# Attention-to-FFN hand-over, reuse of the first q/k buffers, reordered output projection and a software-pipelined second layer norm

A Trainium2 kernel in raw Bass, reviewed for correctness before it was run.

## The reference

~~~python
import numpy as np
import jax
import jax.numpy as jnp
def _softmax(x, axis=-1):
    return jax.nn.softmax(x, axis=axis)
def _gelu(x):
    return jax.nn.gelu(x, approximate=True)
def _silu(x):
    return jax.nn.silu(x)
def _sigmoid(x):
    return jax.nn.sigmoid(x)
def _layernorm(x, axis=-1, eps=1e-05):
    m = jnp.mean(x, axis=axis, keepdims=True)
    v = jnp.var(x, axis=axis, keepdims=True)
    return (x - m) / jnp.sqrt(v + eps)
def _scatter_add(tgt, idx, src, axis=0):
    return tgt.at[idx].add(src)
def _segment_sum(src, seg, n):
    return jax.ops.segment_sum(src, seg, n)
kernel_name = 'mk_seq_postln_d1_jaxref_r8_bc5ac0'
def setup_inputs(seed: int=0):
    np.random.seed(seed)
    _w = jnp.asarray
    def _L0_attn_setup():
        import jax, jax.numpy as jnp
        import numpy as np
        B, S, E, H = (2, 256, 512, 32)
        D = E // H
        ROPE_BASE = 10000.0
        MASK_VAL = -66504.0
        def _rope(x, cos, sin):
            x1, x2 = jnp.split(x, 2, axis=-1)
            return jnp.concatenate([x1 * cos - x2 * sin, x2 * cos + x1 * sin], axis=-1)
        key = jax.random.key(seed)
        k1, k2, k3, k4, k5 = jax.random.split(key, 5)
        return {'hidden_states': jax.random.normal(k1, (B, S, E), dtype=jnp.float32), 'qkv_w': jax.random.normal(k2, (E, 3 * E), dtype=jnp.float32) * 0.02, 'qkv_b': jax.random.normal(k3, (3 * E,), dtype=jnp.float32) * 0.02, 'out_w': jax.random.normal(k4, (E, E), dtype=jnp.float32) * 0.02, 'out_b': jax.random.normal(k5, (E,), dtype=jnp.float32) * 0.02}
    _L0_attn_in = _L0_attn_setup()
    def _L0_ffn_setup():
        import jax, jax.numpy as jnp
        import numpy as np
        NUM_EXPERTS = 8
        RANK = 32
        ALPHA = 16.0
        TOP_K = 2
        TEMPERATURE = 1.0
        GAMMA = 0.5
        SOFT_TOPK_TEMP = 0.5
        N_GRAM = 2
        EPS = 1e-06
        key = jax.random.key(seed)
        ks = jax.random.split(key, 6)
        d_in, d_out = (512, 512)
        Bsz, T = (4, 256)
        x = jax.random.normal(ks[0], (Bsz, T, d_in), dtype=jnp.float32)
        W = jax.random.normal(ks[1], (d_out, d_in), dtype=jnp.float32) / np.sqrt(d_in)
        b = jax.random.normal(ks[2], (d_out,), dtype=jnp.float32) * 0.01
        A = jax.random.normal(ks[3], (d_in, RANK), dtype=jnp.float32) / np.sqrt(d_in)
        Bmat = jax.random.normal(ks[4], (RANK, d_out), dtype=jnp.float32) * 0.01
        LiMEs = jax.random.normal(ks[5], (NUM_EXPERTS, RANK), dtype=jnp.float32) * 0.1
        return {'x': x, 'W': W, 'b': b, 'A': A, 'Bmat': Bmat, 'LiMEs': LiMEs}
    _L0_ffn_in = _L0_ffn_setup()
    _d = {'L0_attn_hidden_states': _L0_attn_in['hidden_states'], 'L0_attn_qkv_w': _L0_attn_in['qkv_w'], 'L0_attn_qkv_b': _L0_attn_in['qkv_b'], 'L0_attn_out_w': _L0_attn_in['out_w'], 'L0_attn_out_b': _L0_attn_in['out_b'], 'L0_ffn_W': _L0_ffn_in['W'], 'L0_ffn_b': _L0_ffn_in['b'], 'L0_ffn_A': _L0_ffn_in['A'], 'L0_ffn_Bmat': _L0_ffn_in['Bmat'], 'L0_ffn_LiMEs': _L0_ffn_in['LiMEs']}
    _x0 = _d['L0_attn_hidden_states']
    _d['L0_attn_hidden_states'] = jax.random.normal(jax.random.fold_in(jax.random.key(seed), 1), (2, 1024, 512), dtype=_x0.dtype)
    del _x0
    return _d
def reference(L0_attn_hidden_states, L0_attn_qkv_w, L0_attn_qkv_b, L0_attn_out_w, L0_attn_out_b, L0_ffn_W, L0_ffn_b, L0_ffn_A, L0_ffn_Bmat, L0_ffn_LiMEs):
    def _L0_attn_ref(hidden_states, qkv_w, qkv_b, out_w, out_b):
        import jax, jax.numpy as jnp
        import numpy as np
        B, S, E, H = (2, 256, 512, 32)
        D = E // H
        ROPE_BASE = 10000.0
        MASK_VAL = -66504.0
        def _rope(x, cos, sin):
            x1, x2 = jnp.split(x, 2, axis=-1)
            return jnp.concatenate([x1 * cos - x2 * sin, x2 * cos + x1 * sin], axis=-1)
        b, s, e = hidden_states.shape
        qkv = hidden_states @ qkv_w + qkv_b
        q, k, v = jnp.split(qkv, 3, axis=-1)
        q = q.reshape(b, s, H, D)
        k = k.reshape(b, s, H, D)
        v = v.reshape(b, s, H, D)
        half = D // 2
        inv_freq = 1.0 / ROPE_BASE ** (jnp.arange(0, half, dtype=jnp.float32) / half)
        ang = jnp.arange(s, dtype=jnp.float32)[:, None] * inv_freq[None, :]
        cos = jnp.cos(ang)[None, :, None, :]
        sin = jnp.sin(ang)[None, :, None, :]
        q = _rope(q, cos, sin)
        k = _rope(k, cos, sin)
        scale = 1.0 / jnp.sqrt(jnp.asarray(D, dtype=hidden_states.dtype))
        scores = jnp.einsum('bqhd,bkhd->bhqk', q, k) * scale
        causal = jnp.tril(jnp.ones((s, s), dtype=scores.dtype))
        scores = scores + (1.0 - causal) * MASK_VAL
        probs = jax.nn.softmax(scores, axis=-1)
        ctx = jnp.einsum('bhqk,bkhd->bqhd', probs, v).reshape(b, s, e)
        return ctx @ out_w + out_b
    def _L0_ffn_ref(x, W, b, A, Bmat, LiMEs):
        import jax, jax.numpy as jnp
        import numpy as np
        NUM_EXPERTS = 8
        RANK = 32
        ALPHA = 16.0
        TOP_K = 2
        TEMPERATURE = 1.0
        GAMMA = 0.5
        SOFT_TOPK_TEMP = 0.5
        N_GRAM = 2
        EPS = 1e-06
        Bsz, T, d_in = x.shape
        E = LiMEs.shape[0]
        scaling = ALPHA / RANK
        H = jnp.einsum('btd,od->bto', x, W) + b
        z = jnp.einsum('btd,dr->btr', x, A)
        anchors = jnp.arange(N_GRAM - 1, T, N_GRAM)
        H_slice = H[:, anchors, :E]
        delta_slice = jnp.einsum('bar,er->bae', z[:, anchors], LiMEs)
        H_scale = jnp.maximum(jnp.max(jnp.abs(H_slice)), EPS)
        d_scale = jnp.maximum(jnp.max(jnp.abs(delta_slice)), EPS)
        logits = ((1.0 - GAMMA) * (H_slice / H_scale) + GAMMA * (delta_slice / d_scale)) / TEMPERATURE
        probs = jax.nn.softmax(logits, axis=-1)
        topk_vals, _ = jax.lax.top_k(probs, TOP_K)
        thresh = topk_vals[..., -1:]
        mask = jax.nn.sigmoid((probs - thresh) / SOFT_TOPK_TEMP)
        weights = probs * mask
        weights = weights / (jnp.sum(weights, axis=-1, keepdims=True) + 1e-09)
        weights_full = jnp.repeat(weights, N_GRAM, axis=1)
        p_mix = jnp.einsum('bte,er->btr', weights_full, LiMEs)
        delta = jnp.einsum('btr,ro->bto', z * p_mix, Bmat) * scaling
        return H + delta
    x = L0_attn_hidden_states
    x = _layernorm(x + _L0_attn_ref(x, L0_attn_qkv_w, L0_attn_qkv_b, L0_attn_out_w, L0_attn_out_b), axis=-1)
    x = _layernorm(x + _L0_ffn_ref(x, L0_ffn_W, L0_ffn_b, L0_ffn_A, L0_ffn_Bmat, L0_ffn_LiMEs), axis=-1)
    return x
_drawn_inputs = setup_inputs
def setup_inputs(seed=0):
    import zlib
    import numpy as np
    out = dict(_drawn_inputs(seed))
    spreads = {}
    factors = {'L0_attn_qkv_w': 3.565,
     'L0_attn_qkv_b': 6.16,
     'L0_attn_out_w': 3.141,
     'L0_attn_out_b': 2.971,
     'L0_ffn_b': 8.0,
     'L0_ffn_A': 8.0,
     'L0_ffn_Bmat': 8.0,
     'L0_ffn_LiMEs': 8.0}
    for name, (base, spread) in spreads.items():
        noise = np.random.default_rng([zlib.crc32(name.encode()), seed]).standard_normal(out[name].shape)
        drawn = base * np.exp(spread * noise) if base else spread * noise
        out[name] = jnp.asarray(drawn.astype(out[name].dtype))
    for name, factor in factors.items():
        out[name] = (out[name] * factor).astype(out[name].dtype)
    return out
~~~

## The kernel before

This version passed the check below.

Parts that the change does not touch are left out, as marked.

~~~python
import concourse.bass as bass
from concourse import mybir
from contextlib import ExitStack
F32, F32R, BF16 = mybir.dt.float32, mybir.dt.float32r, mybir.dt.bfloat16
ALU, ACT, AX = mybir.AluOpType, mybir.ActivationFunctionType, mybir.AxisListType
RMAX = bass.bass_isa.ReduceOp.max
P = 128
BATCH, SEQ, EMB, HEADS = 2, 1024, 512, 32
TOKENS = BATCH * SEQ
DIM = EMB // HEADS
HALF = DIM // 2
KT = EMB // P
HG = 4
GROUPS = BATCH * HEADS // HG
CHUNK = 512
PARTS = 3
ROWS = 6 * DIM
MASK = -66504.0
SCALE = DIM ** -0.5
LN_EPS = 1e-5
TILES = SEQ // P
RING = 3
EXPERTS, RANK = 8, 32
SCALING = 16.0 / RANK
GAMMA = 0.5
FFN = EMB + RANK
FH = FFN // 2
RC = 2 * P
RCHUNKS = TOKENS // RC
STEPS = [(j, h) for j in range(TILES) for h in range(2) if 512 * (h + 1) > P * j]
NS = len(STEPS)
MSTEPS = [(7, 0), (4, 1), (7, 1), (5, 1), (6, 0), (6, 1), (0, 0), (5, 0), (2, 0), (4, 0), (3, 0), (1, 0)]
LEAD = 7
LAG = 2
PRING = 4
M_STEP = NS - LEAD + 1
LAST_0 = max(s for s, (j, h) in enumerate(STEPS) if h == 0)
DIAG = [s for s, (j, h) in enumerate(STEPS) if P * j >= 512 * h]
Q_PARTS = [0, 0, 0, 1, 1, 2]
K_PARTS = [0, 1, 2, 0, 1, 0]
# ... lines 41 to 43 left out
def load_q(sp, qk_scratch, g, q_dst, k_dst, loaded):
# ... lines 45 to 48 left out
    for lo, n in ((0, 3), (3, 2), (5, 1)):
        src = ks[g, 0:n, :, :].rearrange("o a (r h) t -> (o a r) h t", h=HG)
        sp.dma_start(k_dst[DIM * lo:DIM * (lo + n), :, :], src).then_inc(loaded, 16)
def load_chunk(sp, early, ctx_scratch, recip_scratch, b, ts, p):
    for blk in range(KT):
        src = ctx_scratch[bass.ds(b * 8 + 2 * blk, 2), :, :, ts]
        sp.dma_start(early.ctx_raw[p][:, blk, :], src.rearrange("o h d t -> (o h d) t")).then_inc(early.c_loaded[p], 16)
        src = recip_scratch[bass.ds(b * 8 + 2 * blk, 2), :, ts].rearrange("o h t -> (o h) t")
        sp.dma_start(early.recip_b[p][:, blk, :], src.unsqueeze(1).to_broadcast([8, DIM, RC])).then_inc(early.c_loaded[p], 16)
def by_batch(scratch):
    return scratch.rearrange("(b g) h t -> b (g h t)", b=BATCH).rearrange("b (p f) -> p b f", p=P)
class Early:
    def __init__(self, nc, ctx):
        sb = lambda n, s, d=F32: ctx.enter_context(nc.sbuf_tensor(n, s, d))
        sem = lambda n: ctx.enter_context(nc.semaphore(n))
        self.wts = [(sb(f"{n}_hi", [P, KT, w], F32R), sb(f"{n}_lo", [P, KT, w], F32R)) for n, w in (("o", EMB), ("f", FFN))]
        self.w_raw = [sb("o_raw", [P, KT, EMB]), sb("f_raw", [P, KT, FFN])]
        chunks = [w[:, :, :].rearrange("p k e -> p (k e)")[:, 0:2 * KT * RC].rearrange("p (c k t) -> p c k t", c=2, k=KT)
                  for w in self.w_raw]
        self.ctx_raw, self.recip_b = ([c[:, i] for i in range(2)] for c in chunks)
        self.sums, self.recips = sb("sums", [P, BATCH, SEQ * HEADS // P]), sb("recips", [P, BATCH, SEQ * HEADS // P])
        self.c_loaded = [sem(f"c_loaded{i}") for i in range(2)]
        self.sums_in, self.recip_done, self.recip_out = sem("sums_in"), sem("recip_done"), sem("recip_out")
def project_block(nc, t, qk_scratch, v_all, first, consts):
    ident, mask = consts
    xT, wqkv, bqk, bv, cos, sin2 = t["xT"], t["wqkv"], t["bqk"], t["bv"], t["cos"], t["sin2"]
    with ExitStack() as ctx:
        sb = lambda n, s, d=F32: ctx.enter_context(nc.sbuf_tensor(n, s, d))
        sem = lambda n: ctx.enter_context(nc.semaphore(n))
# ... lines 78 to 93 left out
        pair_ps = [ctx.enter_context(nc.psum_tensor(f"pair_ps{i}", [P, 2, 512], F32)) for i in range(2)]
        v_ps = [ctx.enter_context(nc.psum_tensor(f"v_ps{i}", [P, 512], F32)) for i in range(2)]
# ... lines 96 to 110 left out
        STORES = 2 * PARTS * 16
        X_TURN = 2
        PIECES = [(0, 256), (256, 512), (512, 1024), (1024, 1536)]
        PIECE_ORDER = [0, 1, 3, 2]
# ... lines 115 to 118 left out
        def _(sp):
            def load_w(i):
                sp.dma_start(raw_piece(i), wqkv[:, :, PIECES[i][0]:PIECES[i][1]]).then_inc(w_loaded[i], 16)
            load_w(0)
            sp.dma_start(x_raw[:, 0:KT // 2, :], xT[:, 0:KT // 2, 0:CHUNK]).then_inc(x_head_loaded, 16)
            sp.dma_start(x_raw[:, KT // 2:, :], xT[:, KT // 2:, 0:CHUNK]).then_inc(x_loaded, 16)
            load_w(1)
            sp.dma_start(qk_bias[:, :], bqk).then_inc(tables_loaded, 16)
# ... lines 127 to 132 left out
            with sp.Fori(0, BATCH) as b:
                for c in range(2):
# ... lines 135 to 138 left out
                    nxt = (2 * b + 1) * CHUNK if c == 0 else (2 - 2 * b) * CHUNK
                    sp.dma_start(x_raw[:, :, :], xT[:, :, bass.ds(nxt, CHUNK)]).then_inc(x_loaded, 16)
                    for p in range(4):
                        m = 8 * b + 4 * c + p
# ... lines 143 to 149 left out
            for i in range(2):
                sp.wait_ge(stored[i], STORES * 4 + 1)
            sp.wait_ge(w_lo_done, 4)
            load_q(sp, qk_scratch, slice(0, 1), *first)
            for i in range(2):
                sp.wait_ge(stored[i], STORES * 4 * BATCH + 1)
            sp.wait_ge(x_loaded, 16 * 5)
        @block.scalar
        def _(act):
# ... lines 159 to 165 left out
            act.wait_ge(x_head_loaded, 16)
            act.activation(x_hi[0][:, 0:KT // 2, :], x_raw[:, 0:KT // 2, :], ACT.Copy).then_inc(x_head_hi, 1)
            act.wait_ge(x_loaded, 16)
            act.activation(x_hi[0][:, KT // 2:, :], x_raw[:, KT // 2:, :], ACT.Copy).then_inc(x_hi_done, 1)
            for i in PIECE_ORDER[1:]:
                split_w(i)
            act.wait_ge(tables_loaded, 64)
            with act.Fori(0, BATCH) as b:
                for c in range(2):
                    for p in range(5):
# ... lines 176 to 187 left out
                        if p < 4:
                            act.wait_ge(rot_done, m + 1)
                            act.wait_ge(stored[p % 2], STORES * (4 * b + 2 * c + p // 2) + 1)
                            act.activation(parts[p % 2][:, 0], rotated[p % 2][:, :, :], ACT.Copy).then_inc(hi_done, 1)
                        if p == X_TURN:
                            act.wait_ge(x_loaded, 16 * (2 * b + c) + 32)
                            act.activation(x_hi[1 - c][:, :, :], x_raw[:, :, :], ACT.Copy).then_inc(x_hi_done, 1)
        @block.vector
        def _(dve):
# ... lines 197 to 203 left out
            split_w(0)
            for wait, ks in ((x_head_hi, slice(0, KT // 2)), (x_hi_done, slice(KT // 2, KT))):
                dve.wait_ge(wait, 1)
                last = dve.tensor_tensor(x_lo[0][:, ks, :], x_raw[:, ks, :], x_hi[0][:, ks, :].bitcast(F32), ALU.subtract)
# ... lines 208 to 245 left out
        def _(pool):
            pool.memset(ident[:, :], 0.0).then_inc(const_set, 1)
            pool.wait_ge(const_set, 1)
            pool.affine_select(out=ident[:, :], in_=ident[:, :], compare_op=ALU.not_equal, fill=1.0, base=0,
# ... lines 250 to 292 left out
def attention_block(nc, t, qk_scratch, v_all, ctx_scratch, sum_scratch, recip_scratch, first, consts, early):
    with ExitStack() as ctx:
        sb = lambda n, s, d=F32: ctx.enter_context(nc.sbuf_tensor(n, s, d))
        sem = lambda n: ctx.enter_context(nc.semaphore(n))
        NR = ROWS + PARTS
        ident, mask = consts
        q_sb = [first[0]] + [sb(f"q_sb{i}", [P, HG, SEQ], BF16) for i in range(1, RING)]
        k_sb = [first[1]] + [sb(f"k_sb{i}", [P, HG, SEQ], BF16) for i in range(1, RING)]
        v_sb = [sb(f"v_sb{i}", [P, TILES, HG, 32]) for i in range(RING)]
        probs = [sb(f"probs{i}", [P, HG, 512]) for i in range(PRING)]
        ctx_sb = [sb(f"ctx_sb{i}", [P, SEQ]) for i in range(RING)]
        scratch = [sb(f"scratch{i}", [P, 512], BF16) for i in range(3)]
        mx_a = [sb(f"mx_a{i}", [P, HG, TILES]) for i in range(RING)]
        mx_b = sb("mx_b", [P, HG, TILES // 2])
        neg = sb("neg", [32, P])
        neg_rest = sb("neg_rest", [32, P])
        m_parts = [sb(f"m_parts{i}", [32, PARTS, P], BF16) for i in range(RING)]
        wts, w_raw = early.wts, early.w_raw
        st_ps = [ctx.enter_context(nc.psum_tensor(f"st_ps{i}", [P, 512], F32)) for i in range(3)]
        mx_ps = [ctx.enter_context(nc.psum_tensor(f"mx_ps{i}", [P, 512], F32)) for i in range(3)]
        o_ps = ctx.enter_context(nc.psum_tensor("o_ps", [P, 2, 512], F32))
        loaded = [first[2]] + [sem(f"loaded{i}") for i in range(1, RING)]
        m_row = [sem(f"m_row{i}") for i in range(RING)]
        ctx_stored = [sem(f"ctx_stored{i}") for i in range(RING)]
        st_done, exp_done, mask_done, pv_done = sem("st_done"), sem("exp_done"), sem("mask_done"), sem("pv_done")
        mx_done, max_done, comb_done = sem("mx_done"), sem("max_done"), sem("comb_done")
        m_split, m_rest = sem("m_split"), sem("m_rest")
        v_staged, evac_done, const_done = sem("v_staged"), sem("evac_done"), sem("const_done")
        dve_gate, pool_gate = sem("dve_gate"), sem("pool_gate")
        fw_loaded, fw_hi, fw_lo = sem("fw_loaded"), sem("fw_hi"), sem("fw_lo")
        block = ctx.enter_context(nc.Block())
        LOADS = 9 * 16
        STORES = 5 * 16
        G0, G1 = 1, 13
        def turns(eng, body, first, last):
            for g in range(first, G0):
                body(g, g % RING, g // RING, lambda d, g=g: 0 <= g + d < GROUPS)
            with eng.Fori(0, (G1 - G0) // RING) as it:
                for g in range(G0, G0 + RING):
# ... lines 332 to 351 left out
        def _(sp):
            def body(g, r, k, on):
# ... lines 354 to 361 left out
                if on(-1):
                    slot = (r - 1) % RING
                    sp.wait_ge(evac_done, 2 * g)
                    for h in range(HG):
                        sp.dma_start(ctx_scratch[span(g - 1), h, :, :].rearrange("o d t -> (o d) t"),
                                     ctx_sb[slot][32 * h:32 * h + DIM, :]).then_inc(ctx_stored[slot], 16)
                    sp.dma_start(sum_scratch[span(g - 1), :, :].rearrange("o h t -> (o h) t"),
                                 ctx_sb[slot][DIM:P:32, :]).then_inc(ctx_stored[slot], 16)
                if on(1):
                    slot = (r + 1) % RING
                    sp.wait_ge(m_split, g + 2)
                    for part in range(PARTS):
                        sp.dma_start(q_sb[slot][ROWS + part:ROWS + part + 1, :, :].rearrange("o h (i q) -> o (h i) q", q=P),
                                     m_parts[slot][:, part, :]).then_inc(m_row[slot], 16)
                if isinstance(g, int) and g == GROUPS - 2:
                    for slot in range(RING):
                        sp.wait_ge(ctx_stored[slot], STORES * len(range(slot, GROUPS // BATCH, RING)) + 1)
                    sp.dma_start(early.sums[:, 0, :], by_batch(sum_scratch)[:, 0, :]).then_inc(early.sums_in, 16)
                if isinstance(g, int) and g == GROUPS - 1:
                    sp.wait_ge(early.recip_done, 1)
                    sp.dma_start(by_batch(recip_scratch)[:, 0, :], early.recips[:, 0, :]).then_inc(early.recip_out, 16)
                    sp.wait_ge(early.recip_out, 16)
                    sp.wait_ge(fw_lo, 2)
                    for p in range(2):
                        load_chunk(sp, early, ctx_scratch, recip_scratch, 0, slice(RC * p, RC * p + RC), p)
            turns(sp, body, -2, GROUPS + 1)
            for slot in range(RING):
                sp.wait_ge(ctx_stored[slot], STORES * len(range(slot, GROUPS, RING)) + 1)
        @block.gpsimd
        def _(pool):
            for i in range(RING):
                pool.memset(k_sb[i][ROWS:ROWS + PARTS, :, :], 1.0).then_inc(const_done, 1)
                pool.wait_ge(const_done, 2 * i + 1)
                pool.memset(v_sb[i][:, :, :, DIM:32], 1.0).then_inc(const_done, 1)
# ... lines 396 to 400 left out
            def body(g, r, k, on):
                for s in range(NS):
# ... lines 403 to 415 left out
                    if s == M_STEP + 1 and on(1):
# ... lines 417 to 420 left out
                        pool.sem_inc(pool_gate, 1)
                        pool.tensor_copy(m_parts[slot][:, 0, :], neg[:, :]).then_inc(m_rest, 1)
                        pool.wait_ge(m_rest, 3 * g + 4)
                        pool.tensor_tensor(neg_rest[:, :], neg[:, :], m_parts[slot][:, 0, :], ALU.subtract).then_inc(m_rest, 1)
                        pool.wait_ge(m_rest, 3 * g + 5)
                        pool.sem_inc(pool_gate, 1)
                        pool.tensor_copy(m_parts[slot][:, 1, :], neg_rest[:, :]).then_inc(m_rest, 1)
                        pool.wait_ge(m_rest, 3 * g + 6)
                        pool.tensor_tensor(m_parts[slot][:, 2, :], neg_rest[:, :], m_parts[slot][:, 1, :],
# ... lines 430 to 432 left out
        def _(act):
# ... lines 434 to 436 left out
            for i, (hi, lo) in enumerate(wts):
                act.activation(hi[:, :, :], w_raw[i][:, :, :], ACT.Copy).then_inc(fw_hi, 1)
            def body(g, r, k, on):
                for s in range(NS):
                    if s == LAG and on(-1):
                        act.wait_ge(pv_done, NS * g)
                        act.activation(ctx_sb[(r - 1) % RING][:, 512:], o_ps[:, 1, :], ACT.Copy).then_inc(evac_done, 1)
                    if s == NS - 1 and on(0):
                        act.wait_ge(pv_done, NS * g + (LAST_0 + 1))
                        if not (isinstance(g, int) and g < RING):
                            act.wait_ge(ctx_stored[r], STORES * k + 1)
                        act.activation(ctx_sb[r][:, 0:512], o_ps[:, 0, :], ACT.Copy).then_inc(evac_done, 1)
                    if on(0):
                        lo, hi = q_range(s)
# ... lines 451 to 459 left out
        def _(dve):
# ... lines 461 to 490 left out
            turns(dve, body, -2, GROUPS - 1)
            dve.wait_ge(early.sums_in, 16)
            dve.reciprocal(early.recips[:, 0, :], early.sums[:, 0, :]).then_inc(early.recip_done, 1)
        @block.tensor
        def _(pe):
            def score(g, r, s, h):
# ... lines 497 to 501 left out
                pe.matmul(bank[:, 0:hi - lo], k_sb[r][0:NR, h, P * j:P * j + P], q_sb[r][0:NR, h, lo:hi],
                          start=True, stop=True).then_inc(st_done, 1)
            def maxima(slot, unit, bank, ms, h):
                i, half = MSTEPS[ms]
                lo, hi = 512 * half, min(P * (i + 1), 512 * (half + 1))
                if not (isinstance(unit, int) and unit < 3):
                    pe.wait_ge(max_done, unit - 2)
                pe.matmul(mx_ps[bank][:, 0:hi - lo], q_sb[slot][0:ROWS, h, P * i:P * i + P],
                          k_sb[slot][0:ROWS, h, lo:hi], start=True, stop=True).then_inc(mx_done, 1)
            def values(g, r, s):
                j, half = STEPS[s]
# ... lines 513 to 517 left out
                if s in DIAG:
                    pe.wait_ge(mask_done, 4 * len(DIAG) * g + 4 * (DIAG.index(s) + 1))
                else:
                    pe.wait_ge(exp_done, 4 * NS * g + 4 * (s + 1))
# ... lines 522 to 526 left out
            def body(g, r, k, on):
                for s in range(NS):
# ... lines 529 to 535 left out
                    if s == M_STEP and on(1):
# ... lines 537 to 539 left out
                        pe.transpose(mx_ps[bank][0:32, 0:P], mx_a[(r + 1) % RING][:, :, :].rearrange("p h i -> p (h i)"),
                                     ident[:, :]).then_inc(mx_done, 1)
                    for h in range(HG):
                        if on(0):
                            score(g, r, s, h)
                        if on(d):
                            maxima((r + d) % RING, mx_unit(g, s, h), mx_bank(g, r, s, h), ms, h)
                    if s >= LAG and on(0):
                        values(g, r, s - LAG)
                    if s < LAG and on(-1):
                        values(g - 1, (r - 1) % RING, s - LAG + NS)
            turns(pe, body, -2, GROUPS + 1)
def ffn_block(nc, t, v_all, ctx_scratch, sum_scratch, recip_scratch, ident, early, out):
    (o_hi, o_lo), (f_hi, f_lo) = early.wts
    ctx_raw, recip_b, c_loaded = early.ctx_raw, early.recip_b, early.c_loaded
    with ExitStack() as ctx:
        sb = lambda n, s, d=F32: ctx.enter_context(nc.sbuf_tensor(n, s, d))
        sem = lambda n: ctx.enter_context(nc.semaphore(n))
        two = lambda n, s, d=F32: [sb(f"{n}{i}", s, d) for i in range(2)]
        x_rows, x_bias = two("x_rows", [P, 2, EMB]), two("x_bias", [P, 2, EMB])
        ctx_n = sb("ctx_n", [P, KT, 2, P])
        ctx_hi, ctx_lo = two("ctx_hi", [P, KT, 2, P], F32R), two("ctx_lo", [P, KT, 2, P], F32R)
        y_sb, n1 = two("y_sb", [P, 2, EMB]), two("n1", [P, 2, EMB])
        n1_bias = two("n1_bias", [P, 2, EMB])
        nt_hi, nt_lo = two("nt_hi", [P, KT, P], F32R), two("nt_lo", [P, KT, P], F32R)
        res = v_all[:, :, :, :].rearrange("p g j f -> p (g j f)").rearrange("p (c a e) -> p c a e", c=RCHUNKS, a=2)
        z_sb = sb("z_sb", [P, RCHUNKS, 2, RANK])
        h_sl = sb("h_sl", [P, RCHUNKS, EXPERTS])
        o_bias, f_bias = sb("o_bias", [P, EMB]), sb("f_bias", [P, EMB])
        lm = sb("lm", [P, EXPERTS, RANK])
        b_raw = sb("b_raw", [3 * RANK, EMB])
        b_parts = sb("b_parts", [3 * RANK, EMB], F32R)
        eps = sb("eps", [P, 1])
        bn, mv = sb("bn", [P, 2, 6]), sb("mv", [P, 2, 2])
        std, rstd, shift = sb("std", [P, 2]), sb("rstd", [P, 2]), sb("shift", [P, 2])
        z_lm = sb("z_lm", [P, EXPERTS, RANK])
        lm_diag = sb("lm_diag", [RCHUNKS * EXPERTS, RCHUNKS * RANK])
        weight_t = sb("weight_t", [RCHUNKS * EXPERTS, P])
        route = lambda n: sb(n, [P, RCHUNKS, EXPERTS])
# ... lines 579 to 584 left out
        a_ps = [ctx.enter_context(nc.psum_tensor(f"a_ps{i}", [P, 512], F32)) for i in range(2)]
        t_ps = [ctx.enter_context(nc.psum_tensor(f"t_ps{i}", [P, 512], F32)) for i in range(2)]
        f_ps = [ctx.enter_context(nc.psum_tensor(f"f_ps{i}", [P, 2, 512], F32)) for i in range(2)]
# ... lines 588 to 598 left out
        wt_done, wt_copied, mix_done = sem("wt_done"), sem("wt_copied"), sem("mix_done")
        zh_done, zp_ready, zt_done, zpt_done = sem("zh_done"), sem("zp_ready"), sem("zt_done"), sem("zpt_done")
        b_hi, b_ready = sem("b_hi"), sem("b_ready")
        d_done, dve_gate = sem("d_done"), sem("dve_gate3")
        out_stored = [sem(f"out_stored{i}") for i in range(2)]
        block = ctx.enter_context(nc.Block())
        CL = (2 * KT + 1) * 16
        T0, T1 = 1, RCHUNKS - 1
        def turns(eng, body):
            for c in range(-1, T0):
                body(c, c % 2, c // 2, lambda d, c=c: 0 <= c + d < RCHUNKS)
            with eng.Fori(0, (T1 - T0) // 2) as it:
                for c in (T0, T0 + 1):
# ... lines 612 to 614 left out
        span = lambda c, n=1: slice(c, c + n) if isinstance(c, int) else bass.ds(c, n)
        def d_bank(i):
            return a_ps[i][:, :] if i < 2 else f_ps[i - 2][:, 0, :]
        @block.sync
        def _(sp):
            def load_x(c, p):
                sp.dma_start(x_rows[p][:, :, :], t["x"][span(c), :, :].rearrange("o p (a e) -> (o p) a e", a=2))\
                    .then_inc(c_loaded[p], 16)
            def load(b, v):
                for p in range(2):
                    c = RCHUNKS // BATCH * b + 2 * v + p
                    sp.wait_ge(cn_done, c + 1)
                    sp.wait_ge(xb_done, c + 1)
                    lo = 2 * RC * v + RC * p
# ... lines 629 to 631 left out
            load_x(0, 0)
            sp.dma_start(o_bias[:, :], t["bo"].partition_broadcast(P)).then_inc(biases_in, 16)
            sp.dma_start(f_bias[:, :], t["bf"].partition_broadcast(P)).then_inc(biases_in, 16)
            sp.dma_start(lm[:, :, :], t["limes"].partition_broadcast(P).rearrange("p (e r) -> p e r", e=EXPERTS))\
                .then_inc(biases_in, 16)
            load_x(1, 1)
            sp.dma_start(early.sums[:, 1, :], by_batch(sum_scratch)[:, 1, :]).then_inc(early.sums_in, 16)
            load(0, 1)
            sp.wait_ge(early.recip_done, 2)
            sp.dma_start(by_batch(recip_scratch)[:, 1, :], early.recips[:, 1, :]).then_inc(early.recip_out, 16)
            for i in range(3):
                sp.dma_start(b_raw[RANK * i:RANK * i + RANK, :], t["bmat"]).then_inc(consts_in, 16)
            sp.wait_ge(early.recip_out, 32)
            with sp.Fori(0, RCHUNKS // BATCH // 2) as v:
                load(1, v)
# ... lines 647 to 650 left out
            with sp.Fori(0, RCHUNKS // 2) as it:
                for p in range(2):
                    sp.wait_ge(n1_done, 4 * it + (2 * RCHUNKS + 2 * p + 2))
                    sp.dma_start(out[bass.ds(2 * it + p, 1), :, :].rearrange("o p (a e) -> (o p) a e", a=2), n1[p][:, :, :])\
                        .then_inc(out_stored[p], 16)
# ... lines 656 to 658 left out
        def _(pool):
            pool.sem_inc(xb_done, 2)
            pool.memset(lm_diag[:, :], 0.0).then_inc(diag_zero, 1)
            pool.wait_ge(biases_in, 48)
            def body(c, p, k, on):
                if on(1):
                    q = 1 - p
                    pool.wait_ge(c_loaded[q], CL * (k + ((p + 1) // 2 + 1)))
                    if on(-1):
                        pool.wait_ge(y_done, 2 * c)
                    for a in range(2):
                        ins = pool.tensor_tensor(x_bias[q][:, a, :], x_rows[q][:, a, :], o_bias[:, :], ALU.add)
                    ins.then_inc(xb_done, 1)
                if on(0):
# ... lines 673 to 681 left out
        def _(act):
            for i in range(2):
                act.sem_inc(out_stored[i], 1)
            def normalise(c, p, rows):
                act.wait_ge(mv_done, 2 * c + 2)
                act.wait_ge(eps_set, 1)
                act.activation(std[:, :], mv[:, :, 1], ACT.Sqrt, bias=eps[:, 0:1]).then_inc(std_done, 1)
                act.wait_ge(shift_done, c + 1)
                for a in range(2):
                    act.activation(n1[p][:, a, :], rows(a), ACT.Identity, scale=rstd[:, a:a + 1],
                                   bias=shift[:, a:a + 1]).then_inc(n1_done, 1)
            def body(c, p, k, on):
# ... lines 694 to 698 left out
                if on(1):
                    act.wait_ge(cn_done, c + 4)
                    act.activation(ctx_hi[1 - p][:, :, :, :], ctx_n[:, :, :, :], ACT.Copy).then_inc(ch_done, 1)
                if on(0):
                    normalise(c, p, lambda a: y_sb[p][:, a, :])
            turns(act, body)
            act.wait_ge(consts_in, 48)
            act.activation(b_parts[:, :], b_raw[:, :], ACT.Copy).then_inc(b_hi, 1)
            act.wait_ge(e_in, 1)
            act.activation(prob[:, :, :], logits[:, :, :], ACT.Exp, scale=GAMMA).then_inc(e_out, 1)
            act.wait_ge(e_in, 2)
            act.activation(gate[:, :, :], logits[:, :, :], ACT.Exp, scale=-2.0).then_inc(e_out, 1)
            act.wait_ge(e_in, 3)
            for i in (0, 2):
                act.activation(zp_parts[:, :, i, :], zp[:, :, :], ACT.Copy).then_inc(zh_done, 1)
            for i in range(RCHUNKS // 2):
                act.wait_ge(zt_done, i + 1)
                act.activation(zpt[:, 4 * i:4 * i + 4, :], t_ps[i % 2][0:3 * RANK, :].rearrange("p (j q) -> p j q", j=4),
                               ACT.Copy).then_inc(zpt_done, 1)
            with act.Fori(0, RCHUNKS // 2) as it:
                for p in range(2):
                    act.wait_ge(out_stored[p], 16 * it + 1)
                    normalise(2 * it + (RCHUNKS + p), p, lambda a: d_bank(2 * p + a))
        @block.vector
        def _(dve):
            links = [0]
            def link(ins):
                links[0] += 1
                ins.then_inc(chain, 1)
                dve.wait_ge(chain, links[0])
            dve.sem_inc(cn_done, 2)
            dve.sem_inc(r_done, 18)
            dve.memset(eps[:, :], LN_EPS).then_inc(eps_set, 1)
            def statistics(c):
                for a in range(2):
                    dve.wait_ge(bn_done, 2 * c + (a + 1))
                    dve.sem_inc(dve_gate, 1)
                    dve.bn_aggr(mv[:, a, :], bn[:, a, :]).then_inc(mv_done, 1)
                dve.wait_ge(std_done, c + 1)
                dve.reciprocal(rstd[:, :], std[:, :]).then_inc(rstd_done, 1)
                dve.wait_ge(rstd_done, c + 1)
                dve.scalar_tensor_tensor(out=shift[:, :], in0=mv[:, :, 0], scalar=-1.0, in1=rstd[:, :], op0=ALU.mult,
                                         op1=ALU.mult).then_inc(shift_done, 1)
            def body(c, p, k, on):
                if on(-1):
# ... lines 744 to 747 left out
                if on(1):
                    q = 1 - p
                    dve.wait_ge(c_loaded[q], CL * (k + ((p + 1) // 2 + 1)))
                    if on(0):
                        dve.wait_ge(cl_done, c + 1)
                    dve.tensor_tensor(ctx_n[:, :, :, :].rearrange("p k a t -> p k t a"),
                                      ctx_raw[q][:, :, :].rearrange("p k (t a) -> p k t a", a=2),
                                      recip_b[q][:, :, :].rearrange("p k (t a) -> p k t a", a=2), ALU.mult)\
                        .then_inc(cn_done, 1)
                    if isinstance(c, int) and c == 0:
                        dve.wait_ge(early.sums_in, 32)
                        dve.reciprocal(early.recips[:, 1, :], early.sums[:, 1, :]).then_inc(early.recip_done, 1)
                    dve.wait_ge(ch_done, c + 2)
                    dve.tensor_tensor(ctx_lo[q][:, :, :, :], ctx_n[:, :, :, :], ctx_hi[q][:, :, :, :].bitcast(F32),
                                      ALU.subtract).then_inc(cl_done, 1)
                if on(0):
                    dve.wait_ge(xb_done, c + 3)
                    for a in range(2):
                        dve.wait_ge(a_done, 2 * c + (a + 1))
                        dve.tensor_tensor(y_sb[p][:, a, :], a_ps[a][:, :], x_bias[p][:, a, :], ALU.add).then_inc(y_done, 1)
                        dve.wait_ge(y_done, 2 * c + (a + 1))
                        dve.bn_stats(bn[:, a, :], y_sb[p][:, a, :]).then_inc(bn_done, 1)
                    statistics(c)
                if isinstance(c, int) and c == RCHUNKS:
                    dve.wait_ge(b_hi, 1)
                    dve.tensor_tensor(b_parts[2 * RANK:, :], b_raw[2 * RANK:, :], b_parts[2 * RANK:, :].bitcast(F32),
                                      ALU.subtract).then_inc(b_ready, 1)
                if on(-1):
                    q = 1 - p
                    dve.wait_ge(nb_done, c)
                    for a in range(2):
                        dve.wait_ge(f_done, 2 * c + (a - 1))
                        o = res[:, span(c - 1), a, :].rearrange("p o e -> p (o e)")
                        dve.tensor_tensor(o[:, 0:FH], f_ps[a][:, 0, 0:FH], n1_bias[q][:, a, 0:FH], ALU.add).then_inc(r_done, 1)
                        dve.tensor_tensor(o[:, FH:EMB], f_ps[a][:, 1, 0:EMB - FH], n1_bias[q][:, a, FH:EMB],
                                          ALU.add).then_inc(r_done, 1)
                        dve.tensor_copy(z_sb[:, span(c - 1), a, :].rearrange("p o e -> p (o e)"),
                                        f_ps[a][:, 1, EMB - FH:FH]).then_inc(r_done, 1)
                    dve.tensor_tensor(h_sl[:, span(c - 1), :].rearrange("p o e -> p (o e)"), f_ps[1][:, 0, 0:EXPERTS],
                                      f_bias[:, 0:EXPERTS], ALU.add).then_inc(r_done, 1)
# ... lines 788 to 794 left out
            dve.wait_ge(r_done, 9 * RCHUNKS + 18)
            dve.tensor_reduce(peak[:, 0:1], h_sl[:, :, :], AX.XY, ALU.max, apply_absolute_value=True).then_inc(peak_done, 1)
            dve.tensor_reduce(peak[:, 1:2], d_sl[:, :, :], AX.XY, ALU.max, apply_absolute_value=True).then_inc(peak_done, 1)
            dve.wait_ge(reduced, 1)
            link(dve.tensor_scalar(coef[:, :], peak_all[:, :], 1e-6, None, ALU.max))
# ... lines 800 to 830 left out
                                               op0=ALU.mult, op1=ALU.mult)
            ins.then_inc(e_in, 1)
            dve.wait_ge(e_in, 3)
            dve.wait_ge(zh_done, 1)
            dve.tensor_tensor(zp_parts[:, :, 1, :], zp[:, :, :], zp_parts[:, :, 0, :].bitcast(F32), ALU.subtract)\
                .then_inc(zp_ready, 1)
            with dve.Fori(0, RCHUNKS // 2) as it:
                for p in range(2):
                    for a in range(2):
                        dve.wait_ge(d_done, 4 * it + (2 * p + a + 1))
                        dve.bn_stats(bn[:, a, :], d_bank(2 * p + a)).then_inc(bn_done, 1)
                    statistics(2 * it + (RCHUNKS + p))
        @block.tensor
        def _(pe):
            def split_product(dst, terms, width=EMB, col=0):
                for i, (lhs, rhs) in enumerate(terms):
                    for k in range(KT):
                        last = pe.matmul(dst, lhs(k), rhs[:, k, col:col + width], start=(i + k == 0),
                                         stop=(i == 2 and k == KT - 1))
                return last
            def body(c, p, k, on):
                if on(-1):
                    q = 1 - p
                    for a in range(2):
                        pe.wait_ge(n1_done, 2 * c + (a - 1))
                        for kk in range(KT):
                            last = pe.transpose(t_ps[a][:, P * kk:P * kk + P], n1[q][:, a, P * kk:P * kk + P], ident[:, :])
                        last.then_inc(t_done, 1)
                if on(0):
                    pe.wait_ge(cl_done, c + 1)
                    for a in range(2):
                        hi = lambda kk: ctx_hi[p][:, kk, a, :]
                        lo = lambda kk: ctx_lo[p][:, kk, a, :]
                        split_product(a_ps[a][:, :], ((hi, o_hi), (lo, o_hi), (hi, o_lo))).then_inc(a_done, 1)
                if on(-1):
                    for a in range(2):
                        pe.wait_ge(nl_done, 2 * c + (a - 1))
                        pe.wait_ge(r_done, 9 * c + (5 * a + 3))
                        hi = lambda kk: nt_hi[a][:, kk, :]
                        lo = lambda kk: nt_lo[a][:, kk, :]
# ... lines 871 to 878 left out
            def gated(n):
                pe.wait_ge(zpt_done, n // 4 + 1)
                pe.matmul(d_bank(n % 4), zpt[:, n, :], b_parts[:, :], start=False, stop=True).then_inc(d_done, 1)
            pe.wait_ge(r_done, 9 * RCHUNKS + 18)
            for n in range(4):
# ... lines 884 to 888 left out
            pe.wait_ge(wt_copied, 1)
            pe.matmul(t_ps[1][:, 0:RCHUNKS * RANK], weight_t[:, :], lm_diag[:, :], start=True, stop=True).then_inc(mix_done, 1)
            pe.wait_ge(b_ready, 1)
            pe.wait_ge(zh_done, 2)
# ... lines 893 to 906 left out
def build(nc, t, out):
    with ExitStack() as ctx:
        dram = lambda n, s, d: nc.dram_tensor(n, s, d, kind="Internal").ap()
# ... lines 910 to 913 left out
        sb = lambda c, n, s, d: c.enter_context(nc.sbuf_tensor(n, s, d))
        with ExitStack() as early:
            v_all = sb(early, "v_all", [P, GROUPS, TILES, HG * DIM], F32)
            consts = sb(early, "ident", [P, P], F32), sb(early, "mask", [P, 512], F32)
            first = [sb(early, f"{n}_sb0", [P, HG, SEQ], BF16) for n in "qk"] + [early.enter_context(nc.semaphore("loaded0"))]
            project_block(nc, t, qk_scratch, v_all, first, consts)
            prepared = Early(nc, early)
            attention_block(nc, t, qk_scratch, v_all, ctx_scratch, sum_scratch, recip_scratch, first, consts, prepared)
            ffn_block(nc, t, v_all, ctx_scratch, sum_scratch, recip_scratch, consts[0], prepared, out)
def kernel(L0_attn_hidden_states, L0_attn_qkv_w, L0_attn_qkv_b, L0_attn_out_w, L0_attn_out_b, L0_ffn_W, L0_ffn_b,
           L0_ffn_A, L0_ffn_Bmat, L0_ffn_LiMEs):
    import numpy as np
    import concourse.bacc as bacc
    from concourse.bass_utils import run_bass_kernel_spmd
    c = np.ascontiguousarray
# ... lines 929 to 948 left out
    t = {n: nc.dram_tensor(n, a.shape, mybir.dt.from_np(a.dtype), kind="ExternalInput").ap() for n, a in arrays.items()}
    out = nc.dram_tensor("out", (RCHUNKS, P, 2 * EMB), F32, kind="ExternalOutput").ap()
# ... lines 951 to 954 left out
~~~

## The change

The change shortens the tail of attention and the FFN block. The final context stores are awaited inside the FFN block, so `ctx_sb` and `ctx_stored` move into `Early`. The dead q/k buffers of slot 0 become `x_bias` and `n1_bias`, and the x rows get semaphores of their own so that GpSimd need not wait for the context. TensorE starts the first half of a chunk's projection before transposing the previous chunk. The Sqrt table is warmed early, and VectorE takes the statistics of the next output tile while ScalarE computes the standard deviation.

~~~diff
--- before.py
+++ after.py
@@ -56,8 +56,9 @@
         src = recip_scratch[bass.ds(b * 8 + 2 * blk, 2), :, ts].rearrange("o h t -> (o h) t")
         sp.dma_start(early.recip_b[p][:, blk, :], src.unsqueeze(1).to_broadcast([8, DIM, RC])).then_inc(early.c_loaded[p], 16)
 def by_batch(scratch):
     return scratch.rearrange("(b g) h t -> b (g h t)", b=BATCH).rearrange("b (p f) -> p b f", p=P)
+CTX_STORES = 5 * 16
 class Early:
     def __init__(self, nc, ctx):
         sb = lambda n, s, d=F32: ctx.enter_context(nc.sbuf_tensor(n, s, d))
         sem = lambda n: ctx.enter_context(nc.semaphore(n))
@@ -66,8 +67,10 @@
         chunks = [w[:, :, :].rearrange("p k e -> p (k e)")[:, 0:2 * KT * RC].rearrange("p (c k t) -> p c k t", c=2, k=KT)
                   for w in self.w_raw]
         self.ctx_raw, self.recip_b = ([c[:, i] for i in range(2)] for c in chunks)
         self.sums, self.recips = sb("sums", [P, BATCH, SEQ * HEADS // P]), sb("recips", [P, BATCH, SEQ * HEADS // P])
+        self.ctx_sb = [sb(f"ctx_sb{i}", [P, SEQ]) for i in range(RING)]
+        self.ctx_stored = [sem(f"ctx_stored{i}") for i in range(RING)]
         self.c_loaded = [sem(f"c_loaded{i}") for i in range(2)]
         self.sums_in, self.recip_done, self.recip_out = sem("sums_in"), sem("recip_done"), sem("recip_out")
 def project_block(nc, t, qk_scratch, v_all, first, consts):
     ident, mask = consts
@@ -299,9 +302,9 @@
         q_sb = [first[0]] + [sb(f"q_sb{i}", [P, HG, SEQ], BF16) for i in range(1, RING)]
         k_sb = [first[1]] + [sb(f"k_sb{i}", [P, HG, SEQ], BF16) for i in range(1, RING)]
         v_sb = [sb(f"v_sb{i}", [P, TILES, HG, 32]) for i in range(RING)]
         probs = [sb(f"probs{i}", [P, HG, 512]) for i in range(PRING)]
-        ctx_sb = [sb(f"ctx_sb{i}", [P, SEQ]) for i in range(RING)]
+        ctx_sb, ctx_stored = early.ctx_sb, early.ctx_stored
         scratch = [sb(f"scratch{i}", [P, 512], BF16) for i in range(3)]
         mx_a = [sb(f"mx_a{i}", [P, HG, TILES]) for i in range(RING)]
         mx_b = sb("mx_b", [P, HG, TILES // 2])
         neg = sb("neg", [32, P])
@@ -312,18 +315,17 @@
         mx_ps = [ctx.enter_context(nc.psum_tensor(f"mx_ps{i}", [P, 512], F32)) for i in range(3)]
         o_ps = ctx.enter_context(nc.psum_tensor("o_ps", [P, 2, 512], F32))
         loaded = [first[2]] + [sem(f"loaded{i}") for i in range(1, RING)]
         m_row = [sem(f"m_row{i}") for i in range(RING)]
-        ctx_stored = [sem(f"ctx_stored{i}") for i in range(RING)]
         st_done, exp_done, mask_done, pv_done = sem("st_done"), sem("exp_done"), sem("mask_done"), sem("pv_done")
         mx_done, max_done, comb_done = sem("mx_done"), sem("max_done"), sem("comb_done")
         m_split, m_rest = sem("m_split"), sem("m_rest")
         v_staged, evac_done, const_done = sem("v_staged"), sem("evac_done"), sem("const_done")
         dve_gate, pool_gate = sem("dve_gate"), sem("pool_gate")
         fw_loaded, fw_hi, fw_lo = sem("fw_loaded"), sem("fw_hi"), sem("fw_lo")
         block = ctx.enter_context(nc.Block())
         LOADS = 9 * 16
-        STORES = 5 * 16
+        STORES = CTX_STORES
         G0, G1 = 1, 13
         def turns(eng, body, first, last):
             for g in range(first, G0):
                 body(g, g % RING, g // RING, lambda d, g=g: 0 <= g + d < GROUPS)
@@ -384,10 +386,8 @@
                     sp.wait_ge(fw_lo, 2)
                     for p in range(2):
                         load_chunk(sp, early, ctx_scratch, recip_scratch, 0, slice(RC * p, RC * p + RC), p)
             turns(sp, body, -2, GROUPS + 1)
-            for slot in range(RING):
-                sp.wait_ge(ctx_stored[slot], STORES * len(range(slot, GROUPS, RING)) + 1)
         @block.gpsimd
         def _(pool):
             for i in range(RING):
                 pool.memset(k_sb[i][ROWS:ROWS + PARTS, :, :], 1.0).then_inc(const_done, 1)
@@ -548,29 +548,29 @@
                         values(g, r, s - LAG)
                     if s < LAG and on(-1):
                         values(g - 1, (r - 1) % RING, s - LAG + NS)
             turns(pe, body, -2, GROUPS + 1)
-def ffn_block(nc, t, v_all, ctx_scratch, sum_scratch, recip_scratch, ident, early, out):
+def ffn_block(nc, t, v_all, ctx_scratch, sum_scratch, recip_scratch, first, ident, early, out):
     (o_hi, o_lo), (f_hi, f_lo) = early.wts
     ctx_raw, recip_b, c_loaded = early.ctx_raw, early.recip_b, early.c_loaded
     with ExitStack() as ctx:
         sb = lambda n, s, d=F32: ctx.enter_context(nc.sbuf_tensor(n, s, d))
         sem = lambda n: ctx.enter_context(nc.semaphore(n))
         two = lambda n, s, d=F32: [sb(f"{n}{i}", s, d) for i in range(2)]
-        x_rows, x_bias = two("x_rows", [P, 2, EMB]), two("x_bias", [P, 2, EMB])
+        x_bias, n1_bias = ([f.bitcast(F32)[:, 2 * i:2 * i + 2, :] for i in range(2)] for f in first[0:2])
+        x_rows = two("x_rows", [P, 2, EMB])
         ctx_n = sb("ctx_n", [P, KT, 2, P])
         ctx_hi, ctx_lo = two("ctx_hi", [P, KT, 2, P], F32R), two("ctx_lo", [P, KT, 2, P], F32R)
         y_sb, n1 = two("y_sb", [P, 2, EMB]), two("n1", [P, 2, EMB])
-        n1_bias = two("n1_bias", [P, 2, EMB])
         nt_hi, nt_lo = two("nt_hi", [P, KT, P], F32R), two("nt_lo", [P, KT, P], F32R)
         res = v_all[:, :, :, :].rearrange("p g j f -> p (g j f)").rearrange("p (c a e) -> p c a e", c=RCHUNKS, a=2)
         z_sb = sb("z_sb", [P, RCHUNKS, 2, RANK])
         h_sl = sb("h_sl", [P, RCHUNKS, EXPERTS])
         o_bias, f_bias = sb("o_bias", [P, EMB]), sb("f_bias", [P, EMB])
         lm = sb("lm", [P, EXPERTS, RANK])
         b_raw = sb("b_raw", [3 * RANK, EMB])
         b_parts = sb("b_parts", [3 * RANK, EMB], F32R)
-        eps = sb("eps", [P, 1])
+        eps, root_eps = sb("eps", [P, 1]), sb("root_eps", [P, 1])
         bn, mv = sb("bn", [P, 2, 6]), sb("mv", [P, 2, 2])
         std, rstd, shift = sb("std", [P, 2]), sb("rstd", [P, 2]), sb("shift", [P, 2])
         z_lm = sb("z_lm", [P, EXPERTS, RANK])
         lm_diag = sb("lm_diag", [RCHUNKS * EXPERTS, RCHUNKS * RANK])
@@ -601,9 +601,10 @@
         b_hi, b_ready = sem("b_hi"), sem("b_ready")
         d_done, dve_gate = sem("d_done"), sem("dve_gate3")
         out_stored = [sem(f"out_stored{i}") for i in range(2)]
         block = ctx.enter_context(nc.Block())
-        CL = (2 * KT + 1) * 16
+        x_loaded = [sem(f"x_rows_in{i}") for i in range(2)]
+        CL = 2 * KT * 16
         T0, T1 = 1, RCHUNKS - 1
         def turns(eng, body):
             for c in range(-1, T0):
                 body(c, c % 2, c // 2, lambda d, c=c: 0 <= c + d < RCHUNKS)
@@ -618,9 +619,9 @@
         @block.sync
         def _(sp):
             def load_x(c, p):
                 sp.dma_start(x_rows[p][:, :, :], t["x"][span(c), :, :].rearrange("o p (a e) -> (o p) a e", a=2))\
-                    .then_inc(c_loaded[p], 16)
+                    .then_inc(x_loaded[p], 16)
             def load(b, v):
                 for p in range(2):
                     c = RCHUNKS // BATCH * b + 2 * v + p
                     sp.wait_ge(cn_done, c + 1)
@@ -634,8 +635,10 @@
             sp.dma_start(f_bias[:, :], t["bf"].partition_broadcast(P)).then_inc(biases_in, 16)
             sp.dma_start(lm[:, :, :], t["limes"].partition_broadcast(P).rearrange("p (e r) -> p e r", e=EXPERTS))\
                 .then_inc(biases_in, 16)
             load_x(1, 1)
+            for slot in range(RING):
+                sp.wait_ge(early.ctx_stored[slot], CTX_STORES * len(range(slot, GROUPS, RING)) + 1)
             sp.dma_start(early.sums[:, 1, :], by_batch(sum_scratch)[:, 1, :]).then_inc(early.sums_in, 16)
             load(0, 1)
             sp.wait_ge(early.recip_done, 2)
             sp.dma_start(by_batch(recip_scratch)[:, 1, :], early.recips[:, 1, :]).then_inc(early.recip_out, 16)
@@ -662,9 +665,9 @@
             pool.wait_ge(biases_in, 48)
             def body(c, p, k, on):
                 if on(1):
                     q = 1 - p
-                    pool.wait_ge(c_loaded[q], CL * (k + ((p + 1) // 2 + 1)))
+                    pool.wait_ge(x_loaded[q], 16 * (k + ((p + 1) // 2 + 1)))
                     if on(-1):
                         pool.wait_ge(y_done, 2 * c)
                     for a in range(2):
                         ins = pool.tensor_tensor(x_bias[q][:, a, :], x_rows[q][:, a, :], o_bias[:, :], ALU.add)
@@ -707,8 +710,9 @@
             act.wait_ge(e_in, 1)
             act.activation(prob[:, :, :], logits[:, :, :], ACT.Exp, scale=GAMMA).then_inc(e_out, 1)
             act.wait_ge(e_in, 2)
             act.activation(gate[:, :, :], logits[:, :, :], ACT.Exp, scale=-2.0).then_inc(e_out, 1)
+            act.activation(root_eps[:, :], eps[:, :], ACT.Sqrt)
             act.wait_ge(e_in, 3)
             for i in (0, 2):
                 act.activation(zp_parts[:, :, i, :], zp[:, :, :], ACT.Copy).then_inc(zh_done, 1)
             for i in range(RCHUNKS // 2):
@@ -728,13 +732,14 @@
                 dve.wait_ge(chain, links[0])
             dve.sem_inc(cn_done, 2)
             dve.sem_inc(r_done, 18)
             dve.memset(eps[:, :], LN_EPS).then_inc(eps_set, 1)
-            def statistics(c):
+            def aggregate(c):
                 for a in range(2):
                     dve.wait_ge(bn_done, 2 * c + (a + 1))
                     dve.sem_inc(dve_gate, 1)
                     dve.bn_aggr(mv[:, a, :], bn[:, a, :]).then_inc(mv_done, 1)
+            def scales(c):
                 dve.wait_ge(std_done, c + 1)
                 dve.reciprocal(rstd[:, :], std[:, :]).then_inc(rstd_done, 1)
                 dve.wait_ge(rstd_done, c + 1)
                 dve.scalar_tensor_tensor(out=shift[:, :], in0=mv[:, :, 0], scalar=-1.0, in1=rstd[:, :], op0=ALU.mult,
@@ -766,9 +771,10 @@
                         dve.wait_ge(a_done, 2 * c + (a + 1))
                         dve.tensor_tensor(y_sb[p][:, a, :], a_ps[a][:, :], x_bias[p][:, a, :], ALU.add).then_inc(y_done, 1)
                         dve.wait_ge(y_done, 2 * c + (a + 1))
                         dve.bn_stats(bn[:, a, :], y_sb[p][:, a, :]).then_inc(bn_done, 1)
-                    statistics(c)
+                    aggregate(c)
+                    scales(c)
                 if isinstance(c, int) and c == RCHUNKS:
                     dve.wait_ge(b_hi, 1)
                     dve.tensor_tensor(b_parts[2 * RANK:, :], b_raw[2 * RANK:, :], b_parts[2 * RANK:, :].bitcast(F32),
                                       ALU.subtract).then_inc(b_ready, 1)
@@ -833,36 +839,51 @@
             dve.wait_ge(e_in, 3)
             dve.wait_ge(zh_done, 1)
             dve.tensor_tensor(zp_parts[:, :, 1, :], zp[:, :, :], zp_parts[:, :, 0, :].bitcast(F32), ALU.subtract)\
                 .then_inc(zp_ready, 1)
-            with dve.Fori(0, RCHUNKS // 2) as it:
+            def tile_stats(n, i, a):
+                dve.wait_ge(d_done, n + 1)
+                dve.bn_stats(bn[:, a, :], d_bank(i)).then_inc(bn_done, 1)
+            def second_norm(c, p, ahead):
+                tile_stats(2 * c + 1, 2 * p + 1, 1)
+                aggregate(RCHUNKS + c)
+                if ahead:
+                    dve.wait_ge(mv_done, 2 * c + (2 * RCHUNKS + 1))
+                    tile_stats(2 * c + 2, (2 * p + 2) % 4, 0)
+                scales(RCHUNKS + c)
+            tile_stats(0, 0, 0)
+            with dve.Fori(0, RCHUNKS // 2 - 1) as it:
                 for p in range(2):
-                    for a in range(2):
-                        dve.wait_ge(d_done, 4 * it + (2 * p + a + 1))
-                        dve.bn_stats(bn[:, a, :], d_bank(2 * p + a)).then_inc(bn_done, 1)
-                    statistics(2 * it + (RCHUNKS + p))
+                    second_norm(2 * it + p, p, True)
+            for p in range(2):
+                second_norm(RCHUNKS - 2 + p, p, p == 0)
         @block.tensor
         def _(pe):
             def split_product(dst, terms, width=EMB, col=0):
                 for i, (lhs, rhs) in enumerate(terms):
                     for k in range(KT):
                         last = pe.matmul(dst, lhs(k), rhs[:, k, col:col + width], start=(i + k == 0),
                                          stop=(i == 2 and k == KT - 1))
                 return last
+            def project(c, p, a):
+                hi = lambda kk: ctx_hi[p][:, kk, a, :]
+                lo = lambda kk: ctx_lo[p][:, kk, a, :]
+                split_product(a_ps[a][:, :], ((hi, o_hi), (lo, o_hi), (hi, o_lo))).then_inc(a_done, 1)
             def body(c, p, k, on):
+                if on(0):
+                    pe.wait_ge(cl_done, c + 1)
+                    if on(-1):
+                        pe.wait_ge(y_done, 2 * c - 1)
+                    project(c, p, 0)
                 if on(-1):
                     q = 1 - p
                     for a in range(2):
                         pe.wait_ge(n1_done, 2 * c + (a - 1))
                         for kk in range(KT):
                             last = pe.transpose(t_ps[a][:, P * kk:P * kk + P], n1[q][:, a, P * kk:P * kk + P], ident[:, :])
                         last.then_inc(t_done, 1)
                 if on(0):
-                    pe.wait_ge(cl_done, c + 1)
-                    for a in range(2):
-                        hi = lambda kk: ctx_hi[p][:, kk, a, :]
-                        lo = lambda kk: ctx_lo[p][:, kk, a, :]
-                        split_product(a_ps[a][:, :], ((hi, o_hi), (lo, o_hi), (hi, o_lo))).then_inc(a_done, 1)
+                    project(c, p, 1)
                 if on(-1):
                     for a in range(2):
                         pe.wait_ge(nl_done, 2 * c + (a - 1))
                         pe.wait_ge(r_done, 9 * c + (5 * a + 3))
@@ -918,9 +939,9 @@
             first = [sb(early, f"{n}_sb0", [P, HG, SEQ], BF16) for n in "qk"] + [early.enter_context(nc.semaphore("loaded0"))]
             project_block(nc, t, qk_scratch, v_all, first, consts)
             prepared = Early(nc, early)
             attention_block(nc, t, qk_scratch, v_all, ctx_scratch, sum_scratch, recip_scratch, first, consts, prepared)
-            ffn_block(nc, t, v_all, ctx_scratch, sum_scratch, recip_scratch, consts[0], prepared, out)
+            ffn_block(nc, t, v_all, ctx_scratch, sum_scratch, recip_scratch, first, consts[0], prepared, out)
 def kernel(L0_attn_hidden_states, L0_attn_qkv_w, L0_attn_qkv_b, L0_attn_out_w, L0_attn_out_b, L0_ffn_W, L0_ffn_b,
            L0_ffn_A, L0_ffn_Bmat, L0_ffn_LiMEs):
     import numpy as np
     import concourse.bacc as bacc
~~~

## The check

The check is the build for the chip, then a run in the instruction-level simulator with its race detector on. The run must end, and the outputs must be finite and agree with the reference within bounds. The ways it can end:

A. it passes
B. a data race: two accesses to the same memory (SBUF, PSUM or DRAM) that nothing orders, a PSUM bank conflict among them
C. a semaphore race: a wait that different increments can meet, or an increment or clear that is not ordered with a wait and can change what the wait sees
D. deadlock or hang: instructions wait on each other for ever, whether the build finds the cycle, the simulator stops, or the run times out
E. NaN or inf turns up in an output or on the way
F. wrong values: finite, but they differ from the reference by more than the check allows
G. a read of memory that was never written or still holds another tile's data, or an access out of bounds
H. the build refuses the kernel: no space, an operand or instruction that the hardware rules do not allow, or a check of the builder such as low-precision accumulation
I. the chip stops the program with an error

## The review, before the run

**Late context stores.** `ctx_sb` and `ctx_stored` now outlive attention, so no FFN buffer overlays a store still in flight. SP waits for `CTX_STORES * len(range(slot, GROUPS, RING)) + 1`, which is 481, 401 and 401. It does so before it reads batch 1 of `sum_scratch`, and every later `load` follows. Safe.

**x rows.** `x_loaded[q]` gets 16 per load. At c = -1, 0, 1 the pool wait gives 16 on slot 0, 16 on slot 1, then 32 on slot 0, which is right. `CL` becomes 128, matching the eight DMAs of `load_chunk`. Reloading still waits for both `cn_done` and `xb_done`. The two semaphores are entered after `nc.Block()`, so they leave before the block does. That is unusual and a small doubt.

**Reused q/k.** [128, 4, 1024] bf16 is [128, 4, 512] fp32, so each half is [128, 2, 512]. The attention accesses are over at the block boundary. SBUF shrinks by 16 KiB and grows by 12 KiB in FFN. A size-changing `bitcast` taken directly on the tensor is the only build question.

**TensorE order.** `project(c, p, 0)` overwrites `a_ps[0]` after `y_done >= 2c - 1`, which is exactly the read of chunk c-1, a = 0. `project(c, p, 1)` follows the `n1_done >= 2c` wait, which implies both y reads. `cl_done` for chunk c comes from the previous VectorE body, so no cycle appears. `ctx_hi`/`ctx_lo` reuse still follows `a_done`.

**ScalarE.** `root_eps` is written once and never read, and `eps` was awaited earlier. Safe.

**Second norm, counts.** Tile 0 runs before the loop. Chunk c takes tile 2c+1, and chunks 0 to 6 take 2c+2 ahead, so all 16 are covered. Banks are 2p+1 and (2p+2)%4, which is correct. Looking ahead needs tile 2c+2, whose bank was last used by tile 2c-2 of chunk c-1. That chunk's scales are already issued, so there should be no deadlock unless the unseen TensorE loop waits more broadly.

**Second norm, buffers.** `bn[:, 0]` is rewritten only after `dve.wait_ge(mv_done, 2 * c + (2 * RCHUNKS + 1))`. `bn[:, 1]` is covered by the `std_done` chain.

`mv` deserves the least trust. `scales(c-1)` ends with `scalar_tensor_tensor`, which reads `mv[:, :, 0]`. The next `aggregate` writes `mv[:, 0, :]` after waiting only for `bn_done >= 2 * c + (a + 1)`.

In the old order that increment came from a `bn_stats` issued after the shift, so the wait also proved the shift finished. Now it comes from the look-ahead `bn_stats`, issued before the shift.

With numbers, for chunk 1:
- Tiles 0, 1 and 2 bring `bn_done` to 17, 18 and 19.
- Then shift(0) is issued, then tile 3, which will make 20.
- `bn_aggr(mv[:, 0, :])` waits for 19, which is already there.
- Tile 3's wait is `d_done >= 4`. All four banks are still in first use, so nothing in it depends on shift(0).
- `std_done` and `rstd_done` also precede the shift's completion, and VectorE never waits on `shift_done`.

A same-engine write-after-read on `mv[:, 0, 0]` is therefore left to queue order alone. The a = 1 aggregate is safe, because 20 comes from a later instruction.

The kernel treats such pairs as needing a wait: `dve.wait_ge(cl_done, c + 1)` guards only VectorE's own reuse of `ctx_n`, and the new `mv_done` wait does the same for `bn`. The Trainium skill page "VectorE: DVE Perf Modes" says the drain between VectorE operations is not a data-visibility fence, though its measurements are of read-after-write. If the detector exempts same-engine write-after-read, this passes with right values.

**Numerics.** Arithmetic is unchanged; only order and placement move.

Chances: A 0.32, B 0.46, C 0.06, D 0.05, E 0.01, F 0.03, G 0.02, H 0.04, I 0.01.

Forecast: B

## The result

The version failed with a data race.

~~~text
RaceCondition: Single-core race (core 0)
WRITE(mv) without proper synchronization with prior op READ(mv) which is DVE instruction #1612, but this WRITE is only synchronized with DVE instructions through #1611.
Prior Instruction I-8311 : DVE TensorScalarPtr wait:S[rstd_done]>=R[DVE_tmp_8306] out=[dt.float32@shift_set:[[2, 128], [1, 2]]] in=[dt.float32@mv_set:[[4, 128], [2, 2]], -1, dt.float32@rstd_set:[[2, 128], [1, 2]]] op0=AluOpType.mult reverse0=False op1=AluOpType.mult reverse1=False apply_transpose=False is_tensor_scalar_addr=False is_scalar_tensor_tensor=True is_tensor_tensor_scan=False negate_second_output=False  update:S[shift_done]++1
Current Instruction I-8326 : DVE BNStatsAggregate out=[dt.float32@mv_set:[[4, 128], [1, 2]]] in=[dt.float32@bn_set:[[12, 128], [1, 6]]]  update:S[mv_done]++1
~~~

## The repair

A later version passed the same check. Against the failing version:

~~~diff
--- before.py
+++ after.py
@@ -839,18 +839,19 @@
             dve.wait_ge(e_in, 3)
             dve.wait_ge(zh_done, 1)
             dve.tensor_tensor(zp_parts[:, :, 1, :], zp[:, :, :], zp_parts[:, :, 0, :].bitcast(F32), ALU.subtract)\
                 .then_inc(zp_ready, 1)
             def tile_stats(n, i, a):
                 dve.wait_ge(d_done, n + 1)
                 dve.bn_stats(bn[:, a, :], d_bank(i)).then_inc(bn_done, 1)
             def second_norm(c, p, ahead):
                 tile_stats(2 * c + 1, 2 * p + 1, 1)
+                dve.wait_ge(shift_done, RCHUNKS + c)
                 aggregate(RCHUNKS + c)
                 if ahead:
                     dve.wait_ge(mv_done, 2 * c + (2 * RCHUNKS + 1))
                     tile_stats(2 * c + 2, (2 * p + 2) % 4, 0)
                 scales(RCHUNKS + c)
             tile_stats(0, 0, 0)
             with dve.Fori(0, RCHUNKS // 2 - 1) as it:
                 for p in range(2):
                     second_norm(2 * it + p, p, True)
~~~

## Why

The fault lies in the new second layer norm, on the small tile `mv`.

`scales` ends with the `scalar_tensor_tensor` that computes `shift` and reads `mv[:, :, 0]`, the mean of both halves. The next chunk's `aggregate` then executes `dve.bn_aggr(mv[:, a, :], bn[:, a, :])`, which overwrites those means. Both run on VectorE. The wait that `aggregate` puts in front of the write is `dve.wait_ge(bn_done, 2 * c + (a + 1))`, and nothing in the printed code ties the `d_done` wait of the preceding `tile_stats` to the shift.

Before the change, the `bn_stats` that satisfied this wait was issued after the previous chunk's shift. On an in-order engine, its increment therefore also showed that the shift had finished. The change moves that instruction: `tile_stats(2 * c + 2, (2 * p + 2) % 4, 0)` now stands before `scales(RCHUNKS + c)`. For half 0 the wait is still met, but it says nothing about the shift any more.

RCHUNKS is 8, so the first norm leaves `bn_done` at 16. The steps around the first exposed pair are:

- Tile 0 makes 17. In trip 0 with p = 0, tile 1 makes 18, both halves are aggregated, and look-ahead tile 2 makes 19.
- `scales(8)` waits for `std_done`, takes the reciprocal, waits for `rstd_done` and issues the shift.
- With p = 1, tile 3 will make 20. The half-0 aggregate waits for 19, which tile 2 has already supplied.

The strongest ordering the write has is thus the `rstd_done` wait, which reaches the reciprocal just before the shift. That fits the message: the read is DVE instruction #1612 and the write is synchronized only through #1611. The printed write, `mv_set:[[4, 128], [1, 2]]` with no offset, fits half 0. The prior instruction waits on a register value, which fits a shift inside the loop.

The half-1 aggregate is ordered, because 20 comes from an instruction issued after the shift. Chunk 0 is also ordered, because tile 0's `bn_stats` follows the whole first norm. As far as the printed waits show, chunks 1 to 7 are all exposed, the two peeled chunks included: chunk 6 waits for 29, which look-ahead tile 12 supplies, and chunk 7 likewise relies on look-ahead tile 14.

The repair is one line, `dve.wait_ge(shift_done, RCHUNKS + c)`, placed before `aggregate(RCHUNKS + c)`. Each `scales` call adds one to `shift_done`. The first norm brings it to 8, and the second norm's chunk c - 1 brings it to 8 + c, which is the value awaited. The wait names the completion of the last instruction that reads the old `mv`.

It sits in `second_norm`, so it covers the loop and the peeled chunks. The awaited shift precedes it in the same queue, so it adds no cycle. It is a real ordering edge rather than a way of silencing the check, and the repair contains nothing else. The later version passed the same check.

The message does not name the loop trip. The first exposed pair is counted from the code. No run shows wrong values from the race.

## On a chip

Harm on a chip looks unlikely, and no chip run is shown. The Trainium skill's PSUM page says VectorE's queue is strict FIFO, and in the code tile 3's `bn_stats` stands between the tiny read of `mv` and its overwrite. The VectorE page's stale same-engine results are for read-after-write and vanish with one intervening operation; write-after-read is not measured there.

## The review in hindsight

The forecast was right, and the review named the exact pair, `scalar_tensor_tensor` reading `mv[:, :, 0]` against the next `bn_aggr`. The deciding step was asking which instruction now supplies the awaited count: "Now it comes from the look-ahead `bn_stats`, issued before the shift." The worked numbers 17 to 20 then separated the exposed half-0 write from the safe half-1 write, and put the last proven completion just before the shift, as the message does.

One weakness is the 0.32 left for a pass, for which the review names a detector that exempts same-engine write-after-read. The review had already quoted evidence against that. `dve.wait_ge(cl_done, c + 1)` orders only VectorE's own read of `ctx_n` before its own write, and the new `mv_done` wait does the same for `bn`. Those lines supported more confidence.

The review's worked numbers also stop at chunk 1. By the same count, the peeled chunks after the loop are exposed in the same way.

## What to carry to other kernels

When an instruction is moved ahead in a software pipeline, list every wait that its semaphore increment satisfies, and ask what else that increment used to prove. A count can still be reached correctly while no longer covering the last reader of a buffer about to be overwritten. This race detector wants a completion wait or an explicit drain for write-after-read even between two compute instructions of one engine, so check that some wait or drain before the overwrite covers the completion of each earlier reader.
